# A change to a kernel

A Trainium2 kernel in raw Bass for eight cores. Each change is traced through the code before it is run; then its result is given, and at the end why.

## The inputs

The reference program's inputs, by name, type and shape, before any split over the cores:

~~~text
L0_attn_x: float32 [8, 512, 128]
L0_attn_w_q: float32 [128, 64]
L0_attn_w_k: float32 [128, 64]
L0_attn_w_v1: float32 [128, 64]
L0_attn_w_v2: float32 [64, 128]
L0_ffn_w_gate: int32 [384, 128]
L0_ffn_w_up: int32 [384, 128]
L0_ffn_w_down: int32 [128, 384]
L1_attn_gamma: float32 [128]
L1_attn_beta: float32 [128]
L1_attn_Wq: float32 [128, 1024]
L1_attn_Wv: float32 [128, 1024]
L1_attn_Wr: float32 [128, 1024]
L1_attn_u_bias: float32 [8, 128]
L1_attn_v_bias: float32 [8, 128]
L1_attn_Wout: float32 [1024, 128]
L1_attn_bout: float32 [128]
L1_ffn_w_gate: float32 [352, 128]
L1_ffn_w_up: float32 [352, 128]
L1_ffn_w_down: float32 [128, 352]
L2_attn_w_attn: float32 [128, 384]
L2_attn_w_proj: float32 [128, 128]
L2_attn_embk: float32 [128, 8]
L2_attn_embv: float32 [128, 8]
L2_ffn_w_gate: float32 [352, 128]
L2_ffn_w_up: float32 [352, 128]
L2_ffn_w_down: float32 [128, 352]
L3_attn_Wq_down: float32 [128, 1024]
L3_attn_Wk_down: float32 [128, 1024]
L3_attn_Wv_down: float32 [128, 1024]
L3_attn_Wq_up_c: float32 [64, 4]
L3_attn_Wq_up_e: float32 [64, 4]
L3_attn_Wk_up_c: float32 [64, 4]
L3_attn_Wk_up_e: float32 [64, 4]
L3_attn_Wv_up: float32 [64, 8]
L3_attn_Wc: float32 [128, 128]
L3_ffn_router_w: float32 [128, 8]
L3_ffn_router_b: float32 [8]
L3_ffn_expert_up: float32 [8, 512, 128]
L3_ffn_expert_down: float32 [8, 128, 512]
~~~

## The kernel

This version passes the check below. Parts that the changes do not touch are left out, as marked.

~~~python
from contextlib import ExitStack
import numpy as np
import concourse.bass as bass
from concourse import mybir
F32 = mybir.dt.float32
BF16 = mybir.dt.bfloat16
I32 = mybir.dt.int32
ALU = mybir.AluOpType
ACT = mybir.ActivationFunctionType
AX = mybir.AxisListType
P = 128
D = 128
B, S = 8, 512
NT = S // P
# ... lines 15 to 23 left out
        self.sem, self.step = scope.sem(name), step
    def at(self, n):
        return self.sem, n * self.step
class Slots:
    def __init__(self, scope, name, per):
        self.sem, self.per = scope.sem(name), per
    def at(self, i, n):
        return self.sem, i * self.per + n
# ... lines 32 to 46 left out
    def sb(self, name, shape, dt=F32):
        return self.stack.enter_context(self.nc.sbuf_tensor(self.prefix + name, shape, dt))
# ... lines 49 to 93 left out
        self.peak, self.scale, self.rscale = [m.sb("q_" + s, [P, n // 16]) for s in ("peak", "scale", "rscale")]
WARMING = 4
HN, HD = 16, 8
# ... lines 97 to 105 left out
def split_rest(eng, link, src, parts, rest, made):
# ... lines 107 to 109 left out
    eng.tensor_tensor(parts[2], rest, parts[1], ALU.subtract).then_inc(made.sem, 1)
TERM_ROWS = len(TERMS)
CHUNK = 4
CHUNKS = HN // CHUNK
def send_terms(eng, dram, parts, made, side, sem):
    whole = dram[:, :]
    for j in range(3):
        eng.wait_ge(*made[j])
        for n, of in enumerate(TERMS):
            if of[side] == j:
                dst = bass.AP(whole.tensor, whole.offset + n * HD * HN * S, [[S, HN], [HN * S, HD], [1, S]])
                eng.dma_start(dst, parts[:, j, :]).then_inc(sem, 16)
def load_terms(eng, dst, dram, chunk, sem):
    heads = slice(chunk * CHUNK, (chunk + 1) * CHUNK)
    src = dram[:, chunk * CHUNK * S:(chunk + 1) * CHUNK * S]
    eng.dma_start(dst[0:KR6, heads, :].rearrange("r h t -> r (h t)"), src).then_inc(sem, 16)
def ffn_views(rows):
    return rows[:, 0, 0:HID4P], rows[:, 1, 0:HID4P], rows[:, 2, 0:HC4 * D].rearrange("p (c d) -> p c d", c=HC4)
def layers_0_and_1(nc, w, x_in, kept, x_out):
# ... lines 129 to 136 left out
    KD, HID = 64, 384
    HC = HID // P
    x_all, x_own, hT_all, hT_first, ln_dram = kept.x_all, kept.x_own, kept.hT_all, kept.hT_first, kept.ln_dram
    x_new = lambda i: x_all[:, i, :, :] if i else x_own[:, :, :]
    with ExitStack() as stack:
# ... lines 142 to 147 left out
        wg, wu, wd = [m.sb(n, [P, HID]) for n in ("wg", "wu", "wd")]
        half, eps, table_out = m.sb("half", [P, NT]), m.sb("eps", [P, NT]), m.sb("table_out", [P, 1])
# ... lines 150 to 155 stand in the diff
        th, act_in = m.sb("th", [P, 2, S]), m.sb("act_in", [P, 2, S])
        hT = (m.sb("hT", [P, HC, S]), kept.hT)
# ... lines 158 to 161 left out
        ln = m.sb("ln", [P, 2, NT, D])
# ... lines 163 to 177 left out
        wdn = [z.rearrange("p i t d -> p (i t) d") for z in (xn[:, :, :, :], v[:, :, :, :], ln[:, :, :, :])]
        weff = kept.weff
        q4 = QuantBuffers(m, NT * HID4 // 2)
        xn1, xq, xqT = m.sb("xn1", [P, NT * D]), m.sb("xq", [P, NT * D]), m.sb("xqT", [P, S])
        q_all = m.sb("q_all", [P, S, H])
        top, total1, inv1 = [m.sb(n, [P, 2, GROUP]) for n in ("top", "total1", "inv1")]
        mixT = x_all[:, :, :, :].rearrange("p s t d -> p s (t d)")
        hid1 = projected[:, :, :].rearrange("p n t -> p (n t)")[:, 0:NT * HID4]
        hid1T = q_all[:, :, :].rearrange("p t h -> p (t h)")[:, 0:HC4 * S].rearrange("p (c t) -> p c t", c=HC4)
        pY, pF, pG, pU = [m.ps(n, [P, S]) for n in ("pY", "pF", "pG", "pU")]
        pS, pP = m.ps("pS", [P, 2, S]), m.ps("pP", [P, 2, S])
        x_read = [m.sem(f"x_read{s}") for s in range(B)]
        first_loaded, loaded, pool_set = [m.sem(n) for n in ("first_loaded", "loaded", "pool_set")]
# ... lines 191 to 205 stand in the diff
        FFN1_AT = ((0, 1), (2,), (3,))
        query_bank = lambda n: (pU[:, :], pG[:, :], pS[:, 0, :], pS[:, 1, :])[n % 4]
        mix_bank = lambda k: (pP[:, 1, :], pF[:, :])[k % 2]
        weights1_read, ffn1_read, ffn2_read, rows_read, cleared = [m.sem(n) for n in ("weights1_read", "ffn1_read", "ffn2_read", "rows_read", "cleared")]
# ... lines 210 to 212 left out
        rstd_own, q4_set, xn1_made, making_x, making_weights, xq_made, wq_made = [m.ev(n) for n in ("rstd_own", "q4_set", "xn1_made", "making_x", "making_weights", "xq_made", "wq_made")]
# ... lines 214 to 229 left out
        ffn1_weights, ffn2_weights = ffn_weights(1, wnat1), ffn_weights(2, wnat2)
# ... lines 231 to 254 left out
        with nc.Block() as block:
            @block.sync
            def _(sp):
                sp.dma_start(x_all[:, 0, :, :], of_slot(0)).then_inc(x_read[0], 16)
                for dst, src in first_weights:
                    sp.dma_start(dst, src).then_inc(first_loaded, 16)
                for dst, src in weights:
# ... lines 262 to 271 stand in the diff
                for dst, src in ups_weights:
                    sp.dma_start(dst, src).then_inc(ups_read, 16)
# ... lines 274 to 276 left out
                for s in range(B):
                    sp.wait_ge(*ln_made.at(s, 1))
                    sp.dma_start(ln_rows(s), ln[:, s % 2, :, :]).then_inc(ln_sent[s % 2], 16)
                for sent in ln_sent:
# ... lines 281 to 284 left out
                sp.wait_ge(*lnT_ready.at(B - 1, 1))
                for dst, src in wdn_weights:
                    sp.dma_start(dst, src).then_inc(wdn_read, 16)
                sp.wait_ge(cleared, 16 * 2 * kept.SLOTS)
            @block.gpsimd
            def _(pool):
# ... lines 291 to 296 left out
                for up in (upq[:, :, :, :], upk[:, :, :, :], upv[:, :, :]):
# ... lines 298 to 306 stand in the diff
                    pool.tensor_tensor(sg[:, :], s_out[:, :], g[:, i % 2, :], ALU.mult).then_inc(gated.sem, 1)
                    pool.wait_ge(*gated.at(i, 1))
# ... lines 309 to 317 stand in the diff
                        pool.tensor_tensor(rstd1[:, :], rstd1[:, :], half[:, :], ALU.pow).then_inc(rstd_own.sem, 1)
                roots(0)
# ... lines 320 to 329 stand in the diff
                    pool.tensor_scalar(pair(1)[:, :, :, 0], pair(0)[:, :, :, 1], -1.0, None, ALU.mult).then_inc(ups_turned.sem, 1)
# ... lines 331 to 335 left out
            @block.vector
# ... lines 337 to 380 stand in the diff
                        dve.wait_ge(*s_made.at(i - 1, 1))
# ... lines 382 to 391 left out
                def add_last(i):
                    dve.wait_ge(*gated.at(i, 1))
                    dve.tensor_tensor(x_new(i), x_all[:, i, :, :], tokens(sg[:, :]), ALU.add).then_inc(x_made.sem, 1)
                def gate_out(i):
                    dve.wait_ge(*ffn_tanh.at(i, 1))
# ... lines 397 to 406 stand in the diff
                def lowest(i, t):
                    dve.wait_ge(*scored.at(i, t + 1))
                    dve.tensor_reduce(low[:, i % 2, t:t + 1], pS[:, t % 2, 0:(t + 1) * P], AX.X, ALU.min).then_inc(low_made.sem, 1)
                def quantise_inputs():
                    dve.wait_ge(*q4_set.at(2))
                    for wnat, read, count, making, made in ((wnat1, ffn1_read, len(ffn1_weights), making_weights, wq_made),
                                                            (wnat2, ffn2_read, len(ffn2_weights), making_weights2, w2q_made)):
# ... lines 414 to 418 left out
                    dve.wait_ge(*xn1_made.at(1))
                    yield from quantise(dve, Chain(dve, making_x), q4, xn1[:, :], xq[:, :], NT * D)
                    dve.sem_inc(xq_made.sem, 1)
                def relative_rows():
                    dve.wait_ge(weights1_read, 16 * len(weights1))
                    dve.wait_ge(*rel_ready.at(1))
                    by_head = pG[:, 0:HS].rearrange("p (h j) -> p h j", h=H)
# ... lines 426 to 431 left out
                    dve.tensor_tensor(rel_v[:, :, :], rel[:, :, :], rel_next[:, :, :], ALU.add).then_inc(rel_sum.sem, 1)
                    dve.wait_ge(*rel_sum.at(1))
                    dve.tensor_tensor(rel_v[:, :, :], rel_v[:, :, :], vT[:, :].unsqueeze(2).to_broadcast([P, H, B]), ALU.mult).then_inc(rel_kept.sem, 1)
                def keep_wqq():
                    dve.wait_ge(*wqq_ready.at(2))
                    dve.tensor_copy(wqq[:, GROUP:H, :], tokens(pG[:, :])).then_inc(wqq_kept_dve.sem, 1)
                def keep_relative():
# ... lines 439 to 444 left out
                    dve.tensor_copy(g_bias[:, :], pG[0:HS, H * (2 * B + 1):H * (2 * B + 1) + 1]).then_inc(g_kept.sem, 1)
                def keep_queries(n):
                    dve.wait_ge(*q1_ready.at(n + 1))
                    dve.tensor_scalar(q_all[:, :, n], query_bank(n), C, wqu[:, n:n + 1], ALU.mult, ALU.add).then_inc(q1_kept_dve.sem, 1)
                def keep_positions():
                    dve.wait_ge(*pos_ready.at(1))
                    dve.tensor_scalar(pos_all[:, :], pG[0:HS, :], g_bias[:, :], None, ALU.add).then_inc(pos_biased.sem, 1)
# ... lines 452 to 463 left out
                def drop_late_heads():
                    dve.wait_ge(*pos_spread_dve.at(H // 2))
                    dve.wait_ge(*pos_spread_act.at(H // 2))
                    first = pos[0:HS, 0:BT, :].rearrange("k t h -> k (t h)")
# ... lines 468 to 479 stand in the diff
                dve.wait_ge(loaded, 16 * len(weights))
                for src, dst, factor in zip(wint, (wg, wu, wd), (0.5, 1.0, 0.5)):
                    last = dve.tensor_scalar(dst[:, :], src[:, :], float(np.float32(1.0 / 127.0)), factor, ALU.mult, ALU.mult)
                last.then_inc(ffn_made.sem, 1)
# ... lines 484 to 492 stand in the diff
                        relative_rows()
                    if r == B + 1:
                        for _ in steps:
                            pass
                        gate_last(l)
                        keep_relative()
                        add_last(l)
# ... lines 500 to 538 stand in the diff
                    link = Chain(dve, quantising)
# ... lines 540 to 542 left out
                def hidden1(t):
                    dve.wait_ge(*gate1_tanh.at(t + 1))
                    dve.scalar_tensor_tensor(act_in[:, t % 2, 0:HID4], th[:, t % 2, 0:HID4], 1.0, ffn1_banks[t][0][:, 0:HID4], ALU.add, ALU.mult).then_inc(gate1_made.sem, 1)
                    dve.wait_ge(*gate1_made.at(t + 1))
                    dve.tensor_tensor(hid1[:, t * HID4:(t + 1) * HID4], act_in[:, t % 2, 0:HID4], ffn1_banks[t][1][:, 0:HID4], ALU.mult).then_inc(hid1_made.sem, 1)
# ... lines 548 to 555 left out
                steps = quantise_hidden()
                def quantise_beside1(k, n):
                    for _ in range(n if k >= 3 else 0):
# ... lines 559 to 574 left out
                dve.scalar_tensor_tensor(g1, g_th[:, :], 1.0, pF[:, :], ALU.add, ALU.mult).then_inc(g1_made.sem, 1)
# ... lines 576 to 579 left out
                dve.tensor_tensor(x_out[:, :, :], tokens(g1), x_own[:, :, :], ALU.add).then_inc(x1_made.sem, 1)
                dve.wait_ge(*x1_made.at(1))
            @block.scalar
            def _(act):
                def exps(i, t):
                    act.wait_ge(*low_made.at(i, t + 1))
                    if t >= 2:
                        act.wait_ge(*probT_ready.at(i, t - 1))
                    elif i:
                        act.wait_ge(*probT_ready.at(i - 1, t + 3))
                    n = (t + 1) * P
                    act.activation(prob[:, t % 2, 0:n], pS[:, t % 2, 0:n], ACT.Exp, bias=low[:, i % 2, t:t + 1], scale=-1.0,
                                   accum_out=total[:, i % 2, t:t + 1]).then_inc(exp_made.sem, 1)
                def keep_probT(i, t):
                    act.wait_ge(*probT_ready.at(i, t + 1))
                    if t >= 2:
                        act.wait_ge(*attended.at(i, t - 1))
                    elif i:
# ... lines 598 to 605 stand in the diff
                def keep_lnT(i):
                    act.wait_ge(*lnT_ready.at(i, 1))
                    spread = hT_all[:, :].rearrange("p (t s) -> p t s", s=B)[:, :, i]
                    if i < 2:
                        act.activation(hT_first[:, i, :], pP[:, 0, :], ACT.Identity, bias=betaT[:, :], scale=gammaT[:, :])
                    act.activation(spread, pP[:, 0, :], ACT.Identity, bias=betaT[:, :], scale=gammaT[:, :]).then_inc(lnT_kept.sem, 1)
                def keep_wqq():
                    act.wait_ge(*wqq_ready.at(1))
                    act.copy(wqq[:, 0:GROUP, :], tokens(pU[:, :])).then_inc(wqq_kept_act.sem, 1)
                def keep_wvo(half_of):
                    act.wait_ge(*wvo_ready.at(half_of + 1))
                    act.copy(wvo[:, half_of * S:(half_of + 1) * S], pU[:, :]).then_inc(wvo_kept.sem, 1)
                def keep_queries(n):
                    act.wait_ge(*g_kept.at(1))
                    act.wait_ge(*q1_ready.at(n + 1))
                    act.activation(q_all[:, :, n], query_bank(n), ACT.Identity, bias=wqu[:, n:n + 1], scale=C).then_inc(q1_kept_act.sem, 1)
                def spread_positions(heads):
                    act.wait_ge(*pos_biased.at(1))
                    for n in heads:
# ... lines 625 to 630 stand in the diff
                    i, a, l = r, r - 1, r - 2
                    front, attends = i < B, 0 <= a < B
                    if attends:
                        exps(a, 0)
                        exps(a, 1)
                    if front:
                        act.wait_ge(*q_ready.at(i, 1))
                        act.copy(qT[:, i % 2, :], pG[:, :]).then_inc(q_kept.sem, 1)
                        act.wait_ge(*v_ready.at(i, 1))
                        if i >= 2:
                            act.wait_ge(*attended.at(i - 2, NT))
# ... lines 642 to 659 stand in the diff
                        act.activation(g_th[:, :], pF[:, :], ACT.Tanh).then_inc(ffn_tanh.sem, 1)
                        keep_probT(a, 3)
                    if r == B:
# ... lines 663 to 668 stand in the diff
                        keep_wvo(1)
# ... lines 670 to 683 left out
                def gate1(t):
# ... lines 685 to 687 left out
                    act.activation(th[:, t % 2, 0:HID4], ffn1_banks[t][0][:, 0:HID4], ACT.Tanh).then_inc(gate1_tanh.sem, 1)
# ... lines 689 to 751 left out
            def _(pe):
                def scores(i, t):
                    if t >= 2:
                        pe.wait_ge(*exp_made.at(i, t - 1))
                    elif i:
                        pe.wait_ge(*exp_made.at(i - 1, t + 3))
                    n = (t + 1) * P
                    pe.matmul(pS[:, t % 2, 0:n], qT[:, i % 2, t * P:n], xnT[:, i % 2, 0:n], start=True, stop=True)
                    pe.matmul(pS[:, t % 2, t * P:n], identb[:, :], maskb[:, :], start=False, stop=True,
                              skip_group_check=True).then_inc(scored.sem, 1)
                def turn(i, t):
                    pe.wait_ge(*exp_made.at(i, t + 1))
                    if t >= 2:
                        pe.wait_ge(*probT_kept.at(i, t - 1))
                    elif t == 0 and i >= 2:
                        pe.wait_ge(*lnT_kept.at(i - 2, 1))
                    elif t == 1 and i + 1 < B:
                        pe.wait_ge(*xT_kept.at(i + 1, 1))
                    elif i:
                        pe.wait_ge(*probT_kept.at(i - 1, t + 3))
                    for u in range(t + 1):
                        last = pe.transpose(pP[:, t % 2, u * P:(u + 1) * P], prob[:, t % 2, u * P:(u + 1) * P], ident[:, :])
                    last.then_inc(probT_ready.sem, 1)
                def turn_ln(i):
                    pe.wait_ge(*ln_made.at(i, 1))
# ... lines 777 to 780 left out
                    for t in range(NT):
                        last = pe.transpose(pP[:, 0, t * P:(t + 1) * P], ln[:, i % 2, t, :], ident[:, :])
                    last.then_inc(lnT_ready.sem, 1)
                def turn_x(i):
                    pe.wait_ge(*xn_made.at(i, 1))
# ... lines 786 to 789 left out
                    for t in range(NT):
                        last = pe.transpose(pP[:, 1, t * P:(t + 1) * P], xn[:, i % 2, t, :], ident[:, :])
                    last.then_inc(xT_ready.sem, 1)
                def attend(i, t):
                    pe.wait_ge(*probT_kept.at(i, t + 1))
                    if t == 0 and i:
                        pe.wait_ge(*s_made.at(i - 1, 1))
                    for u in range(t + 1):
# ... lines 798 to 812 stand in the diff
                        pe.wait_ge(*g_made.at(i - 1, 1))
                    for c in range(HC):
                        last = pe.matmul(pF[:, t * P:(t + 1) * P], hT[i % 2][:, c, t * P:(t + 1) * P], wd[:, c * D:(c + 1) * D],
                                         start=(c == 0), stop=(c == HC - 1))
                    if t == NT - 1:
                        last.then_inc(ffn_ready.sem, 1)
                def relative_rows():
                    pe.wait_ge(weights1_read, 16 * len(weights1))
                    pe.wait_ge(*gate_made.at(B - 1, HC))
                    for n in range(H):
                        last = pe.matmul(pG[:, n * B:(n + 1) * B], wr[:, n, :], peT[:, :], start=True, stop=True)
                    last.then_inc(rel_ready.sem, 1)
                def query_products(half_of):
                    if half_of:
                        pe.wait_ge(*rel_made.at(1))
                    else:
                        pe.wait_ge(*h_made.at(B - 1, HC))
# ... lines 830 to 851 left out
                def positions():
                    pe.wait_ge(*g_kept.at(1))
                    pe.matmul(pG[0:HS, :], g_own[:, :], hT_first[:, 0, :], start=True, stop=False)
                    pe.matmul(pG[0:HS, :], g_next[:, :], hT_first[:, 1, :], start=False, stop=True).then_inc(pos_ready.sem, 1)
# ... lines 856 to 887 left out
                for r in ROUNDS:
                    i, a, l = r, r - 1, r - 2
                    front, attends = i < B, 0 <= a < B
                    if attends:
# ... lines 892 to 899 stand in the diff
                        pe.wait_ge(*xT_kept.at(i, 1))
                        if i:
# ... lines 902 to 941 stand in the diff
                        positions()
# ... lines 943 to 951 left out
                    if attends:
                        attend(a, 3)
# ... lines 954 to 1072 left out
def layer2(nc, w, kept, x_in, x_out):
# ... lines 1074 to 1081 left out
    with ExitStack() as stack:
# ... lines 1083 to 1095 left out
        wg, wu, wd = kept.ffn2
# ... lines 1097 to 1100 left out
        stat, mv, rstd = m.sb("stat", [P, NT, 6]), m.sb("mv", [P, NT, 2]), m.sb("rstd", [P, NT])
        xn, xnT = m.sb("xn", [P, NT, D]), m.sb("xnT", [P, S])
# ... lines 1103 to 1112 left out
        th, act_in = m.sb("th", [P, 2, HID4]), m.sb("act_in", [P, HID4])
# ... lines 1114 to 1137 left out
        stats_made = m.ev("stats_made")
        quantising = m.ev("quantising")
        centred, rstd_made, xn_made = m.ev("centred"), m.ev("rstd_made"), m.ev("xn_made")
        xT_ready, xT_kept = m.ev("xT_ready"), m.ev("xT_kept")
        proj_ready = m.ev("proj_ready")
        q_kept = m.ev("q_kept")
        q_split, k_split, k_kept = m.ev("q_split"), m.ev("k_split"), m.ev("k_kept")
        v_kept = m.ev("v_kept")
        xq_made, xqT_ready, xqT_kept = m.ev("xq_made"), m.ev("xqT_ready"), m.ev("xqT_kept")
        gu_ready, gate_tanh, hid_made = m.ev("gu_ready"), m.ev("gate_tanh"), m.ev("hid_made")
# ... lines 1148 to 1194 left out
        with nc.Block() as block:
            @block.sync
            def _(sp):
# ... lines 1198 to 1235 left out
                for k in range(2, HN + LEAD + 2):
                    if 0 <= k - 4 < len(weights3):
                        dst, src = weights3[k - 4]
# ... lines 1239 to 1249 left out
            def _(pool):
# ... lines 1251 to 1274 left out
            def _(dve):
                dve.wait_ge(pool_set, 3)
                def normalise():
# ... lines 1278 to 1313 left out
                steps = quantise_hidden()
                def lowest(n):
# ... lines 1316 to 1364 left out
            def _(act):
# ... lines 1366 to 1398 left out
                def exps(n):
                    h = n // NT
                    act.wait_ge(*low_made.at(n + 1))
                    if n == 0:
                        act.wait_ge(pool_set, 9)
                    if h >= 3 and n % NT == 0:
                        act.wait_ge(*probT_ready.at(NT * (h - 2)))
                        act.wait_ge(*of_head(band_sent, h - 3))
                    act.activation(prob[:, h % 3, at_prob(n):at_prob(n) + k_of(n)], pS[:, n % SB, 0:k_of(n)], ACT.Exp, bias=low[:, n:n + 1], scale=-1.0,
                                   accum_out=total[:, total_at(n):total_at(n) + 1]).then_inc(exp_made.sem, 1)
# ... lines 1409 to 1423 left out
                def gate():
                    act.wait_ge(*ffn_ready.at(1))
                    act.activation(g_th[:, :, :], pA[:, :].rearrange("p (t d) -> p t d", t=NT), ACT.Tanh, scale=0.5).then_inc(g_tanh.sem, 1)
# ... lines 1427 to 1440 left out
            def _(pe):
# ... lines 1442 to 1493 left out
                def scores(n):
                    h, t, k = n // NT, n % NT, k_of(n)
                    if n >= SB:
                        pe.wait_ge(*exp_made.at(n - SB + 1))
                    pe.matmul(pS[:, n % SB, 0:k], qs[:, h, t * P:k], ks[:, h, 0:k], start=True, stop=True)
                    pe.matmul(pS[:, n % SB, t * P:k], identb[:, :], maskb[:, :], start=False, stop=True,
                              skip_group_check=True).then_inc(scored.sem, 1)
                def turn(n):
                    pe.wait_ge(*exp_made.at(n + 1))
                    bank_free(pe, ("item", n))
                    for u in range(n % NT + 1):
                        last = pe.transpose(pT[:, bank_of["item", n], u * P:(u + 1) * P],
                                            prob[:, n // NT % 3, at_prob(n) + u * P:at_prob(n) + (u + 1) * P], ident[:, :])
                    last.then_inc(probT_ready.sem, 1)
                def attend(n):
                    h, t = n // NT, n % NT
                    kept_wait(pe, n)
                    for u in range(t + 1):
                        last = pe.matmul(pY[half_rows(h), t * P:(t + 1) * P], vz[:, u, h, :], probT[:, n % 3, u * P:(u + 1) * P],
                                         start=False, stop=True, skip_group_check=True)
                    last.then_inc(attended.sem, 1)
# ... lines 1515 to 1535 left out
                def down():
                    pe.wait_ge(*hidT_kept.at(HC4))
                    for t in range(NT):
                        for c in range(HC4):
                            rows_of = min(P, HID4 - c * P)
                            last = pe.matmul(pA[:, t * D:(t + 1) * D], hidT[0:rows_of, c, t * P:(t + 1) * P], wd[0:rows_of, c, :],
                                             start=(c == 0), stop=(c == HC4 - 1))
                    last.then_inc(ffn_ready.sem, 1)
# ... lines 1544 to 1578 left out
def layer3(nc, w, kept, x_in, x_out, result, result_sent):
    PIECES = 3
    with ExitStack() as stack:
# ... lines 1582 to 1590 left out
        stat, mv, rstd = m.sb("stat", [P, NT, 6]), m.sb("mv", [P, NT, 2]), m.sb("rstd", [P, NT])
        xn, xnT = m.sb("xn", [P, NT, D]), m.sb("xnT", [P, S])
# ... lines 1593 to 1616 left out
        stats_made = m.ev("stats_made")
        centred, rstd_made, xn_made = m.ev("centred"), m.ev("rstd_made"), m.ev("xn_made")
        xT_ready, xT_kept = m.ev("xT_ready"), m.ev("xT_kept")
# ... lines 1620 to 1622 left out
        v_kept = m.ev("v_kept")
# ... lines 1624 to 1630 left out
        up_ready, hid_made = m.ev("up_ready"), m.ev("hid_made")
# ... lines 1632 to 1651 left out
        with nc.Block() as block:
            @block.sync
            def _(sp):
# ... lines 1655 to 1674 left out
            def _(pool):
# ... lines 1676 to 1692 left out
            def _(dve):
                def normalise():
                    for t in range(NT):
                        last = dve.bn_stats(stat[:, t, :], x_in[:, t, :])
                    last.then_inc(stats_made.sem, 1)
                    dve.wait_ge(*stats_made.at(1))
                    for t in range(NT):
                        last = dve.bn_aggr(mv[:, t, :], stat[:, t, :])
                    last.then_inc(centred.sem, 1)
                    dve.wait_ge(*rstd_made.at(2))
                    for t in range(NT):
                        last = dve.tensor_scalar(xn[:, t, :], x_in[:, t, :], mv[:, t, 0:1], rstd[:, t:t + 1], ALU.subtract, ALU.mult)
                    last.then_inc(xn_made.sem, 1)
# ... lines 1706 to 1867 left out
                def up(e, c):
                    n = e * FC + c
                    if n >= 3:
                        pe.wait_ge(*hid_made.at(n - 2))
                    elif n == 0:
                        pe.wait_ge(*turned.at(1))
                    elif n == 2:
                        pe.wait_ge(*turned.at(2))
                    pe.matmul(up_bank(n), wup[:, e, c * P:(c + 1) * P], xnT[:, :], start=True, stop=True).then_inc(up_ready.sem, 1)
                def down(e, t):
                    if t == 0:
                        pe.wait_ge(*hid_made.at((e + 1) * FC))
                        if e >= 2:
                            pe.wait_ge(*added.at(e - 1))
                    if e == 0 and t == 0:
                        pe.wait_ge(down_loaded, 16)
                    for c in range(FC):
                        last = pe.matmul(down_bank(e)[:, t * D:(t + 1) * D], hid[:, e % 2, c, t * P:(t + 1) * P], wdown[:, e * FC + c, :],
                                         start=(c == 0), stop=(c == FC - 1))
                    if t == NT - 1:
                        last.then_inc(down_ready.sem, 1)
# ... lines 1889 to 1913 left out
                def attend(h):
                    pe.wait_ge(*exp_made.at(PIECES * (h + 1)))
                    for u in range(NT):
                        at = place_of[u]
                        last = pe.matmul(pY[:, h // HH, u * P:S], v_at(u, h), probT[:, h % 3, at:at + S - u * P],
                                         start=(h % HH == 0 and u == 0), stop=(h % HH == HH - 1 and u == NT - 1),
                                         skip_group_check=True)
                    last.then_inc(attended.sem, 1)
# ... lines 1922 to 2012 left out
class Kept:
    def __init__(self, nc, stack, early):
        sb = lambda until, name, shape: until.enter_context(nc.sbuf_tensor(name, shape, F32))
# ... lines 2016 to 2022 left out
        self.x_all = sb(early, "x_all", [P, B, NT, D])
        self.x_own = sb(early, "x_own", [P, NT, D])
        self.hT_all, self.hT_first = sb(early, "hT_all", [P, S * B]), sb(early, "hT_first", [P, 2, S])
        self.ln_dram = nc.dram_tensor("ln_rows", (S * B, D), F32).ap()
    def for_layer3(self, nc, stack):
        sb = lambda until, name, shape: until.enter_context(nc.sbuf_tensor(name, shape, F32))
# ... lines 2029 to 2053 left out
~~~

## The check

Each version is built for the chip and then run in the instruction-level simulator with its race detector on. The run must end, and the outputs must be finite and agree with the reference within bounds. A version can fail by a data race, a semaphore race, a deadlock, NaN or inf, wrong values, a read of memory that it has not written, or a refusal by the build. The simulator fills memory that was never written with NaN and refuses most reads of bytes that still belong to an earlier tile. The race detector takes semaphore waits and drains, with what follows from them, as order. Queue order serves between TensorE's matmuls and transposes, except in the row-tile case below; on another engine it does not order a compute instruction's write after an earlier compute instruction's read, whatever the distance. It also counts as data races, when nothing orders them, two engines on one PSUM bank and 32-partition quadrant, reads included; two matmuls from different row tiles of one tiling mode into one bank and quadrant; and two Pool instructions in which different Q7 cores both read or both write the same 16 partitions, the cores being counted from each operand's start partition. A wait on an engine's compute instruction covers its earlier compute instructions. Most reads of SBUF or PSUM bytes last written under another tensor's name are refused, padding included.

## Change 1, to the kernel above

~~~diff
--- before.py
+++ after.py
@@ -150,6 +150,7 @@
         stat, mv, rstd = m.sb("stat", [P, NT, 6]), m.sb("mv", [P, NT, 2]), m.sb("rstd", [P, NT])
         stat1, mv1, rstd1 = m.sb("stat1", [P, NT, 6]), m.sb("mv1", [P, NT, 2]), m.sb("rstd1", [P, NT])
         rstd12 = m.sb("rstd12", [P, NT])
+        shift, shift12 = m.sb("shift", [P, NT]), m.sb("shift12", [P, NT])
         xn, projected = m.sb("xn", [P, 2, NT, D]), m.sb("projected", [P, 4, S])
         xnT, qT = projected[:, 0:2, :], projected[:, 2:4, :]
         v = m.sb("v", [P, 2, NT, D])
@@ -191,15 +192,15 @@
         products_ready, products_kept, ffn_made = [m.ev(n) for n in ("products_ready", "products_kept", "ffn_made")]
         ln_sent = [m.sem(f"ln_sent{n}") for n in range(2)]
         per = lambda name, n: m.slots(name, n)
-        stats_made, centred, rstd_made, xn_made = per("stats_made", 1), per("centred", 1), per("rstd_made", 2), per("xn_made", 1)
+        stats_made, centred, rstd_made, xn_made = per("stats_made", 1), per("centred", 1), per("rstd_made", 4), per("xn_made", 1)
         xT_ready, xT_kept = per("xT_ready", 1), per("xT_kept", 1)
         q_ready, q_kept, v_ready, v_kept = per("q_ready", 1), per("q_kept", 1), per("v_ready", 1), per("v_kept", 1)
-        gu_ready, gate_tanh, gate_made, h_made = [per(n, HC) for n in ("gu_ready", "gate_tanh", "gate_made", "h_made")]
+        gate_ready, up_ready, gate_tanh, gate_made, h_made = [per(n, HC) for n in ("gate_ready", "up_ready", "gate_tanh", "gate_made", "h_made")]
         scored, low_made, exp_made = per("scored", NT), per("low_made", NT), per("exp_made", NT)
         probT_ready, probT_kept, attended = per("probT_ready", NT), per("probT_kept", NT), per("attended", NT)
         ffn_ready, ffn_tanh, g_made = per("ffn_ready", 1), per("ffn_tanh", 1), per("g_made", 1)
         inv_made, s_made, gated, x_made = per("inv_made", 1), per("s_made", 1), per("gated", 1), per("x_made", 1)
-        stats1_made, centred1, rstd1_made, ln_made = per("stats1_made", 1), per("centred1", 1), per("rstd1_made", 2), per("ln_made", 1)
+        stats1_made, centred1, rstd1_made, ln_made = per("stats1_made", 1), per("centred1", 1), per("rstd1_made", 4), per("ln_made", 1)
         lnT_ready, lnT_kept = per("lnT_ready", 1), per("lnT_kept", 1)
         pT, pO = pP[:, 0, :], pY
         ffn1_banks = ((pG, pU), (pT, pP[:, 1, :]), (pF, pY), (pG, pU))
@@ -262,10 +263,12 @@
                     sp.dma_start(dst, src).then_inc(loaded, 16)
                 for s in range(1, B):
                     sp.dma_start(x_all[:, s, :, :], of_slot(s)).then_inc(x_read[s], 16)
-                for dst, src in ffn1_weights:
-                    sp.dma_start(dst, src).then_inc(ffn1_read, 16)
-                for dst, src in ffn2_weights:
-                    sp.dma_start(dst, src).then_inc(ffn2_read, 16)
+                    if s == 2:
+                        for dst, src in ffn1_weights:
+                            sp.dma_start(dst, src).then_inc(ffn1_read, 16)
+                    if s == 5:
+                        for dst, src in ffn2_weights:
+                            sp.dma_start(dst, src).then_inc(ffn2_read, 16)
                 for dst, src in weights1:
                     sp.dma_start(dst, src).then_inc(weights1_read, 16)
                 sp.wait_ge(*q4_set.at(6))
@@ -298,9 +301,15 @@
                     pool.memset(up, 0.0).then_inc(q4_set.sem, 1)
                 def roots(i):
                     pool.wait_ge(*centred.at(i, 1))
+                    if i:
+                        pool.wait_ge(*xn_made.at(i - 1, 1))
                     pool.tensor_tensor(rstd[:, :], mv[:, :, 1], eps[:, :], ALU.add).then_inc(rstd_made.sem, 1)
                     pool.wait_ge(*rstd_made.at(i, 1))
                     pool.tensor_tensor(rstd[:, :], rstd[:, :], half[:, :], ALU.pow).then_inc(rstd_made.sem, 1)
+                    pool.wait_ge(*rstd_made.at(i, 2))
+                    pool.tensor_tensor(shift[:, :], mv[:, :, 0], rstd[:, :], ALU.mult).then_inc(rstd_made.sem, 1)
+                    pool.wait_ge(*rstd_made.at(i, 3))
+                    pool.tensor_scalar(shift[:, :], shift[:, :], -1.0, None, ALU.mult).then_inc(rstd_made.sem, 1)
                 def gate_and_add(i):
                     pool.wait_ge(*s_made.at(i, 1))
                     pool.wait_ge(*g_made.at(i, 1))
@@ -309,9 +318,15 @@
                     pool.tensor_tensor(x_new(i), x_all[:, i, :, :], tokens(sg[:, :]), ALU.add).then_inc(x_made.sem, 1)
                 def roots_twice(i):
                     pool.wait_ge(*centred1.at(i, 1))
+                    if i:
+                        pool.wait_ge(*ln_made.at(i - 1, 1))
                     pool.tensor_scalar(rstd12[:, :], mv1[:, :, 1], 1 + EPS, EPS ** 2, ALU.mult, ALU.add).then_inc(rstd1_made.sem, 1)
                     pool.wait_ge(*rstd1_made.at(i, 1))
                     pool.tensor_tensor(rstd12[:, :], rstd12[:, :], half[:, :], ALU.pow).then_inc(rstd1_made.sem, 1)
+                    pool.wait_ge(*rstd1_made.at(i, 2))
+                    pool.tensor_tensor(shift12[:, :], mv1[:, :, 0], rstd12[:, :], ALU.mult).then_inc(rstd1_made.sem, 1)
+                    pool.wait_ge(*rstd1_made.at(i, 3))
+                    pool.tensor_scalar(shift12[:, :], shift12[:, :], -1.0, None, ALU.mult).then_inc(rstd1_made.sem, 1)
                     if i == 0:
                         pool.tensor_tensor(rstd1[:, :], mv1[:, :, 1], eps[:, :], ALU.add).then_inc(rstd_own.sem, 1)
                         pool.wait_ge(*rstd_own.at(1))
@@ -320,10 +335,10 @@
                 for r in ROUNDS:
                     if 0 <= r - 2 < B - 1:
                         gate_and_add(r - 2)
+                    if 0 <= r - 2:
+                        roots_twice(r - 2)
                     if r + 1 < B:
                         roots(r + 1)
-                    if 0 <= r - 2:
-                        roots_twice(r - 2)
                 pool.wait_ge(ups_read, 16 * len(ups_weights))
                 for up in (upq, upk):
                     pair = lambda a: up[:, :, a, HD // 2:].rearrange("p g (a b) -> p g a b", b=2)
@@ -337,44 +352,45 @@
             def _(dve):
                 def centre(i):
                     dve.wait_ge(x_read[i], 16)
+                    if i:
+                        dve.wait_ge(*centred.at(i - 1, 1))
                     for t in range(NT):
                         last = dve.bn_stats(stat[:, t, :], x_all[:, i, t, :])
                     last.then_inc(stats_made.sem, 1)
                     dve.wait_ge(*stats_made.at(i, 1))
                     if i:
-                        dve.wait_ge(*rstd_made.at(i - 1, 2))
+                        dve.wait_ge(*rstd_made.at(i - 1, 4))
                     for t in range(NT):
                         last = dve.bn_aggr(mv[:, t, :], stat[:, t, :])
                     last.then_inc(centred.sem, 1)
-                def normalise(i):
-                    dve.wait_ge(*rstd_made.at(i, 2))
-                    if i >= 2:
-                        dve.wait_ge(*xT_ready.at(i - 2, 1))
-                    for t in range(NT):
-                        last = dve.tensor_scalar(xn[:, i % 2, t, :], x_all[:, i, t, :], mv[:, t, 0:1], rstd[:, t:t + 1], ALU.subtract, ALU.mult)
-                    last.then_inc(xn_made.sem, 1)
                 def centre_again(i):
                     dve.wait_ge(*x_made.at(i, 1))
+                    if i:
+                        dve.wait_ge(*centred1.at(i - 1, 1))
+                    if i == 1:
+                        dve.wait_ge(*xn1_made.at(1))
                     for t in range(NT):
                         last = dve.bn_stats(stat1[:, t, :], x_new(i)[:, t, :])
                     last.then_inc(stats1_made.sem, 1)
                     dve.wait_ge(*stats1_made.at(i, 1))
+                    if i:
+                        dve.wait_ge(*rstd1_made.at(i - 1, 4))
                     for t in range(NT):
                         last = dve.bn_aggr(mv1[:, t, :], stat1[:, t, :])
                     last.then_inc(centred1.sem, 1)
-                def normalise_twice(i):
+                def normalise_own():
+                    dve.wait_ge(*rstd_own.at(2))
+                    for t in range(NT):
+                        last = dve.tensor_scalar(xn1[:, t * D:(t + 1) * D], x_own[:, t, :], mv1[:, t, 0:1], rstd1[:, t:t + 1], ALU.subtract, ALU.mult)
+                    last.then_inc(xn1_made.sem, 1)
+                def normalise_last(i):
                     dve.wait_ge(*rstd1_made.at(i, 2))
-                    if i >= 2:
-                        dve.wait_ge(ln_sent[i % 2], 16 * (i // 2))
-                        dve.wait_ge(*lnT_ready.at(i - 2, 1))
+                    dve.wait_ge(ln_sent[i % 2], 16 * (i // 2))
+                    dve.wait_ge(*lnT_ready.at(i - 2, 1))
+                    dve.wait_ge(*ln_made.at(i - 1, 1))
                     for t in range(NT):
                         last = dve.tensor_scalar(ln[:, i % 2, t, :], x_new(i)[:, t, :], mv1[:, t, 0:1], rstd12[:, t:t + 1], ALU.subtract, ALU.mult)
                     last.then_inc(ln_made.sem, 1)
-                    if i == 0:
-                        dve.wait_ge(*rstd_own.at(2))
-                        for t in range(NT):
-                            last = dve.tensor_scalar(xn1[:, t * D:(t + 1) * D], x_own[:, t, :], mv1[:, t, 0:1], rstd1[:, t:t + 1], ALU.subtract, ALU.mult)
-                        last.then_inc(xn1_made.sem, 1)
                 def attention_out(i):
                     dve.wait_ge(*exp_made.at(i, NT))
                     if i:
@@ -397,10 +413,14 @@
                     if i >= 2:
                         dve.wait_ge(*gated.at(i - 2, 1))
                     dve.scalar_tensor_tensor(g[:, i % 2, :], g_th[:, :], 1.0, pF[:, :], ALU.add, ALU.mult).then_inc(g_made.sem, 1)
+                def gate_in(i, c):
+                    dve.wait_ge(*gate_tanh.at(i, c + 1))
+                    if c == 2:
+                        dve.wait_ge(*h_made.at(i, 1))
+                    dve.scalar_tensor_tensor(act_in[:, c % 2, :], th[:, c % 2, :], 1.0, pG[:, :], ALU.add, ALU.mult).then_inc(gate_made.sem, 1)
                 def hidden(i, c):
-                    dve.wait_ge(*gate_tanh.at(i, c + 1))
-                    dve.scalar_tensor_tensor(act_in[:, c % 2, :], th[:, c % 2, :], 1.0, pG[:, :], ALU.add, ALU.mult).then_inc(gate_made.sem, 1)
                     dve.wait_ge(*gate_made.at(i, c + 1))
+                    dve.wait_ge(*up_ready.at(i, c + 1))
                     if i >= 2:
                         dve.wait_ge(*ffn_ready.at(i - 2, 1))
                     dve.tensor_tensor(hT[i % 2][:, c, :], act_in[:, c % 2, :], pU[:, :], ALU.mult).then_inc(h_made.sem, 1)
@@ -468,12 +488,10 @@
                     dve.tensor_tensor(first, first, late[:, :], ALU.mult).then_inc(pos_made.sem, 1)
                 steps = quantise_inputs()
                 def quantise_beside(r, n):
-                    if 2 <= r < B:
-                        for _ in range(n):
-                            next(steps, None)
+                    for _ in range(n if 1 <= r <= B else 0):
+                        next(steps, None)
                 dve.wait_ge(pool_set, 2)
                 centre(0)
-                normalise(0)
                 dve.wait_ge(*products_ready.at(1))
                 dve.tensor_copy(wv[:, :], pY[:, 0:D])
                 dve.tensor_scalar(wqk[:, :], pY[:, D:2 * D], -float(KD) ** -0.5, None, ALU.mult).then_inc(products_kept.sem, 1)
@@ -484,9 +502,6 @@
                 for r in ROUNDS:
                     i, a, l = r, r - 1, r - 2
                     front, attends = i < B, 0 <= a < B
-                    if attends:
-                        lowest(a, 0)
-                        lowest(a, 1)
                     if 0 <= l:
                         attention_out(l)
                     if r == B:
@@ -500,39 +515,45 @@
                         centre_again(l)
                         keep_positions()
                         keep_weights1(0)
-                        normalise_twice(l)
+                        normalise_last(l)
                         keep_weights1(2)
                         for n in (1, 3, 5):
                             keep_queries(n)
                             if n > 1:
                                 spread_positions(range(n - 3, n - 1))
+                    if attends:
+                        lowest(a, 0)
+                    quantise_beside(r, 1)
+                    if attends:
+                        lowest(a, 1)
+                    quantise_beside(r, 2)
+                    if 0 <= l < B - 1:
+                        centre_again(l)
+                    if attends:
+                        lowest(a, 2)
                     if i + 1 < B:
                         centre(i + 1)
-                    quantise_beside(r, 2)
-                    if attends:
-                        lowest(a, 2)
-                    if 0 <= l < B - 1:
-                        centre_again(l)
                     if front:
+                        gate_in(i, 0)
                         hidden(i, 0)
-                    quantise_beside(r, 2)
                     if attends:
                         lowest(a, 3)
                     if r == B:
                         keep_wqq()
-                    if i + 1 < B:
-                        normalise(i + 1)
-                    quantise_beside(r, 2)
+                    quantise_beside(r, 3)
+                    if front:
+                        gate_in(i, 1)
+                    quantise_beside(r, 1)
                     if front:
                         hidden(i, 1)
-                    if 0 <= l < B - 1:
-                        normalise_twice(l)
+                    if l == 0:
+                        normalise_own()
                     quantise_beside(r, 2)
                     if attends:
                         gate_out(a)
                     if front:
+                        gate_in(i, 2)
                         hidden(i, 2)
-                    quantise_beside(r, 2)
                 keep_queries(7)
                 drop_late_heads()
                 def quantise_hidden():
@@ -598,8 +619,23 @@
                         act.wait_ge(*attended.at(i - 1, t + 3))
                     act.copy(probT[:, t % 2, 0:(t + 1) * P], pP[:, t % 2, 0:(t + 1) * P]).then_inc(probT_kept.sem, 1)
                 def gate(i, c):
-                    act.wait_ge(*gu_ready.at(i, c + 1))
+                    act.wait_ge(*gate_ready.at(i, c + 1))
                     act.activation(th[:, c % 2, :], pG[:, :], ACT.Tanh).then_inc(gate_tanh.sem, 1)
+                def normalise(i):
+                    act.wait_ge(*rstd_made.at(i, 4))
+                    if i >= 2:
+                        act.wait_ge(*xT_ready.at(i - 2, 1))
+                    for t in range(NT):
+                        last = act.activation(xn[:, i % 2, t, :], x_all[:, i, t, :], ACT.Identity, bias=shift[:, t:t + 1], scale=rstd[:, t:t + 1])
+                    last.then_inc(xn_made.sem, 1)
+                def normalise_twice(i):
+                    act.wait_ge(*rstd1_made.at(i, 4))
+                    if i >= 2:
+                        act.wait_ge(ln_sent[i % 2], 16 * (i // 2))
+                        act.wait_ge(*lnT_ready.at(i - 2, 1))
+                    for t in range(NT):
+                        last = act.activation(ln[:, i % 2, t, :], x_new(i)[:, t, :], ACT.Identity, bias=shift12[:, t:t + 1], scale=rstd12[:, t:t + 1])
+                    last.then_inc(ln_made.sem, 1)
                 def keep_xT(i):
                     act.wait_ge(*xT_ready.at(i, 1))
                     act.copy(xnT[:, i % 2, :], pP[:, 1, :]).then_inc(xT_kept.sem, 1)
@@ -625,6 +661,7 @@
                         act.activation(pos[0:HS, :, n], pos_all[:, :], ACT.Copy, scale=own_head[:, n:n + 1]).then_inc(pos_spread_act.sem, 1)
                 act.wait_ge(pool_set, 2)
                 act.activation(table_out[:, :], half[:, 0:1], ACT.Tanh)
+                normalise(0)
                 keep_xT(0)
                 act.wait_ge(loaded, 16 * len(weights))
                 for r in ROUNDS:
@@ -642,18 +679,21 @@
                         act.copy(v[:, i % 2, :, :], tokens(pU[:, :])).then_inc(v_kept.sem, 1)
                     if attends:
                         keep_probT(a, 0)
-                        exps(a, 2)
-                        keep_probT(a, 1)
                     if front:
                         gate(i, 0)
+                    if attends:
+                        keep_probT(a, 1)
                     if r == B:
                         keep_wqq()
                     if attends:
-                        exps(a, 3)
-                        keep_probT(a, 2)
+                        exps(a, 2)
+                    if 0 <= l < B - 1:
+                        normalise_twice(l)
                     if front:
                         gate(i, 1)
                     if attends:
+                        exps(a, 3)
+                        keep_probT(a, 2)
                         act.wait_ge(*ffn_ready.at(a, 1))
                         if a:
                             act.wait_ge(*g_made.at(a - 1, 1))
@@ -663,6 +703,8 @@
                         keep_wvo(0)
                     if front:
                         gate(i, 2)
+                    if i + 1 < B:
+                        normalise(i + 1)
                     if r == B + 1:
                         act.wait_ge(*xqT_ready.at(1))
                         act.copy(xqT[:, :], pS[:, 0, :]).then_inc(xqT_kept.sem, 1)
@@ -798,15 +840,20 @@
                         last = pe.matmul(pY[:, t * P:(t + 1) * P], probT[:, t % 2, u * P:(u + 1) * P], v[:, i % 2, u, :],
                                          start=(u == 0), stop=(u == t))
                     last.then_inc(attended.sem, 1)
-                def gate_up(i, c):
+                def gate(i, c):
                     if i == 0 and c == 0:
                         pe.wait_ge(*ffn_made.at(1))
                     if c:
                         pe.wait_ge(*gate_made.at(i, c))
-                    pe.matmul(pG[:, :], wg[:, c * P:(c + 1) * P], xnT[:, i % 2, :], start=True, stop=True)
+                    else:
+                        pe.wait_ge(*q_kept.at(i, 1))
+                    pe.matmul(pG[:, :], wg[:, c * P:(c + 1) * P], xnT[:, i % 2, :], start=True, stop=True).then_inc(gate_ready.sem, 1)
+                def up(i, c):
                     if c:
                         pe.wait_ge(*h_made.at(i, c))
-                    pe.matmul(pU[:, :], wu[:, c * P:(c + 1) * P], xnT[:, i % 2, :], start=True, stop=True).then_inc(gu_ready.sem, 1)
+                    else:
+                        pe.wait_ge(*v_kept.at(i, 1))
+                    pe.matmul(pU[:, :], wu[:, c * P:(c + 1) * P], xnT[:, i % 2, :], start=True, stop=True).then_inc(up_ready.sem, 1)
                 def down(i, t):
                     pe.wait_ge(*h_made.at(i, HC))
                     if t == 0 and i:
@@ -892,8 +939,11 @@
                         if a == 0:
                             pe.wait_ge(*v_kept.at(a, 1))
                             pe.wait_ge(loaded, 16 * len(weights))
+                        down(a, 0)
                         scores(a, 0)
                         scores(a, 1)
+                        down(a, 1)
+                        scores(a, 2)
                     if r == B:
                         relative_rows()
                     if front:
@@ -902,40 +952,41 @@
                             pe.wait_ge(*gate_made.at(i - 1, HC))
                         pe.matmul(pG[:, :], wqk[:, :], xnT[:, i % 2, :], start=True, stop=True).then_inc(q_ready.sem, 1)
                     if attends:
-                        down(a, 0)
-                        down(a, 1)
+                        turn(a, 0)
                     if front:
                         for t in range(NT):
                             last = pe.matmul(pU[:, t * P:(t + 1) * P], xnT[:, i % 2, t * P:(t + 1) * P], wv[:, :], start=True, stop=True)
                         last.then_inc(v_ready.sem, 1)
                     if attends:
-                        turn(a, 0)
-                        scores(a, 2)
                         turn(a, 1)
                     if r == B:
                         query_products(0)
                     if front:
-                        pe.wait_ge(*q_kept.at(i, 1))
-                        pe.wait_ge(*v_kept.at(i, 1))
-                        gate_up(i, 0)
+                        gate(i, 0)
+                        up(i, 0)
                     if attends:
-                        attend(a, 0)
-                        down(a, 2)
-                        attend(a, 1)
                         scores(a, 3)
                     if front:
-                        gate_up(i, 1)
+                        gate(i, 1)
+                    if attends:
+                        down(a, 2)
+                        attend(a, 0)
+                        attend(a, 1)
+                        down(a, 3)
+                        turn(a, 2)
+                    if front:
+                        up(i, 1)
                     if r == B:
                         query_products(1)
                     if attends:
-                        turn(a, 2)
-                        attend(a, 2)
-                        down(a, 3)
                         turn(a, 3)
                     if front:
-                        gate_up(i, 2)
+                        gate(i, 2)
+                        up(i, 2)
                     if r == B:
                         value_products(0)
+                    if attends:
+                        attend(a, 2)
                     if r == B + 1:
                         turn_own()
                         value_products(1)
~~~

### Trace

1. The diff, hunk by hunk.
- Buffers: `shift` and `shift12`, each [P, 4] F32, are added.
- Semaphores: `rstd_made` and `rstd1_made` go from 2 to 4 counts per sequence. `gu_ready` splits into `gate_ready` and `up_ready`, HC = 3 counts each.
- SP: the `ffn1_weights` and `ffn2_weights` loads move in among the x loads.
- Pool: `roots` and `roots_twice` each gain a wait and two ops. `roots_twice(r - 2)` moves before `roots(r + 1)`.
- DVE functions: `normalise` and most of `normalise_twice` go; `normalise_own`, `normalise_last` and `gate_in` appear; the centre functions gain waits.
- DVE rounds: `lowest(a, 0)` and `lowest(a, 1)` move behind `attention_out` and the `r == B` and `r == B + 1` blocks. The quantise steps are spread again.
- ACT: gains `normalise` and `normalise_twice`; `exps(a, 2)`, `exps(a, 3)` and the gates are reordered.
- PE: `gate_up` splits into `gate` (pG) and `up` (pU). `down`, `scores`, `turn` and `attend` are reordered; `scores(a, 2)` now precedes the `r == B` call.

2. Are the new statistics ordered? `roots(i)` makes rstd at counts 4i+1 and 4i+2, and shift at 4i+3 and 4i+4, with a wait between each pair. ACT `normalise(i)` waits for `rstd_made.at(i, 4)`: 4 for i = 0, 16 for i = 3, 32 for i = 7. Each `shift` element is written before ACT reads it. The next overwrite of rstd and shift waits for `xn_made.at(i - 1, 1)`, which ACT raises on its last read. DVE rewrites `mv` only after `rstd_made.at(i - 1, 4)`, and no DVE reader of `mv` remains. `stat` is protected by `centred.at(i - 1, 1)`.

3. The second set: `mv1` is rewritten after `rstd1_made.at(i - 1, 4)`, and for i = 1 also after `xn1_made.at(1)`, which covers `normalise_own`. `rstd12` and `shift12` are rewritten after `ln_made.at(i - 1, 1)`. `ln_made` is incremented by ACT for sequences 0 to 6 and by DVE for 7. DVE's `dve.wait_ge(*ln_made.at(i - 1, 1))` waits for 7 first, so the two incrementing engines are ordered.

4. Are the new ACT operands legal? `bias=shift[:, t:t + 1]` and `scale=rstd[:, t:t + 1]` are [P, 1] SBUF pointers. The Trainium skill's "ScalarE: Activation LUTs" gives scale and bias as immediates or per-partition pointers, applied as one fused multiply-add. The result is x·rstd − mean·rstd, so the formula holds.

5. Can Pool overwrite `x_all[i]` while ACT still reads it in `normalise(i)`? `gate_and_add(i)` waits for `s_made.at(i, 1)`. That follows the attention of sequence i, which follows `xn_made(i)` through `turn_x`, the projections and the scores. The read is ordered first.

6. The FFN split. `gate(i, 0)` waits for `q_kept` before overwriting pG, and `up(i, 0)` for `v_kept` before overwriting pU. Later chunks wait for `gate_made.at(i, c)` and `h_made.at(i, c)`. DVE reads pG only after ACT's `gate_tanh`, so the two engines do not meet on that bank. For `act_in[0]`, chunk 2 waits for `h_made.at(i, 1)`. Chunk 0 of the next sequence follows `down(a, 0)`, which has waited for `h_made.at(a, HC)`, then `gate_ready` and `gate_tanh`. The same `down(a, 0)` protects pU before the V product.

7. A middle round, r = 4 (i = 4, a = 3, l = 2).
- DVE runs `attention_out(2)`, whose `attended.at(2, NT)` came in round 3. `lowest(3, 0)` needs `scored` from `scores(3, 0)`, which PE issues after `down(3, 0)`.
- ACT `exps(3, 0)` then frees PE's `scores(3, 2)`, whose wait is `exp_made.at(i, t - 1)` = `exp_made.at(3, 1)`.
- `centre_again(2)` waits for Pool's `gate_and_add(2)`, whose `g_made(2)` is from round 3. `roots_twice(2)` then frees ACT's `normalise_twice(2)`.
- `hidden(4, 1)` needs `up(4, 1)`, behind `turn(3, 2)`. That turn needs only `exps(3, 2)` and `keep_probT(3, 0)`, both ahead of `gate(4, 1)` on ACT.
- `keep_probT(3, 3)` needs `turn(3, 3)`, which follows `exps(3, 3)` and `keep_probT(3, 1)`. No cycle appears in this round.

8. First rounds: r = 0 has no attention. `normalise(0)` on ACT waits for Pool's `roots(0)`, freed by DVE `centre(0)`, before `keep_xT(0)`. At r = 1, `down(0, 0)` waits for `h_made.at(0, 3)`, raised by `hidden(0, 2)` in round 0. These advance.

9. Round r = B = 8 (a = 7, l = 6, front false). DVE has extra work here. Did moving `lowest` behind it matter? The new DVE order is `attention_out(6)`, then under `if r == B:` the call `relative_rows()`, and only afterwards `lowest(a, 0)`. DVE's `relative_rows` holds `dve.wait_ge(*rel_ready.at(1))`.

10. Who raises `rel_ready`? PE's `relative_rows`, by `last.then_inc(rel_ready.sem, 1)`. In the new PE order this call comes after `down(a, 0)`, `scores(a, 0)`, `scores(a, 1)`, `down(a, 1)` and `scores(a, 2)`. For t = 2, `scores` executes `pe.wait_ge(*exp_made.at(i, t - 1))`, which is `exp_made.at(7, 1)` = 29.

11. Who supplies count 29? ACT's `exps(7, 0)`, which first waits for `low_made.at(7, 1)` = 29. That count comes only from DVE's `lowest(7, 0)`. Sequences 0 to 6 give 28 of each, so no earlier increment can stand in.

12. The cycle closes:
- DVE stands at `rel_ready >= 1`, ahead of `lowest(7, 0)`.
- ACT stands at `low_made >= 29`, ahead of `exps(7, 0)`.
- PE stands at `exp_made >= 29` in `scores(7, 2)`, ahead of `relative_rows`.

Before the change, both sides of this were open: DVE ran `lowest(a, 0)` and `lowest(a, 1)` before `relative_rows`, and PE ran `relative_rows` right after `scores(a, 1)`. Each engine takes its stream in order, so nothing can pass these waits.

13. Could `attention_out(6)` or a left-out line break the cycle? `attention_out(6)` concerns sequence 6 and raises no `low_made`. The printed loop has `lowest(a, 0)` once, after the `r == B` block, and PE's call once, after `scores(a, 2)`.

14. Remaining places: in the same round, `query_products(1)` waits for `rel_made`, behind the same block. The moved SP loads have no wait in front of them in the printed lines. The waits of `quantise` around them are partly left out, and nothing is concluded from that.

15. Weighing: the statistics, the ACT reads and the split gate are closed by printed waits. The three-engine cycle in round 8 does not depend on timing and stands on every schedule. No race is visible before it. The run is expected to stop with DVE, ACT and PE waiting on each other.

Verdict before the run: it deadlocks (chance of passing: 3 in 100).

### Result

The version deadlocked.

~~~text
DeadlockException: Deadlock detected!
simulate(): machine quiescent with 20 timeline(s) still parked — deadlock:
  core 0 I-125: parked on SemWait { wait: SyncWait { sync_type: semaphore, id: 148, ant_name: Some("a_ln_made"), wait_mode: sem_ge_imm, wait_value: Some(7), wait_reg: None }, receive_overhead_ns: 0 }
  core 0 I-1530: parked on SemWait { wait: SyncWait { sync_type: semaphore, id: 133, ant_name: Some("a_low_made"), wait_mode: sem_ge_imm, wait_value: Some(29), wait_reg: None }, receive_overhead_ns: 4 }
  core 0 I-2405: parked on SemWait { wait: SyncWait { sync_type: semaphore, id: 134, ant_name: Some("a_exp_made"), wait_mode: sem_ge_imm, wait_value: Some(29), wait_reg: None }, receive_overhead_ns: 29 }
  core 0 I-312: parked on SemWait { wait: SyncWait { sync_type: semaphore, id: 146, ant_name: Some("a_centred1"), wait_mode: sem_ge_imm, wait_value: Some(7), wait_reg: None }, receive_overhead_ns: 8 }
  core 0 I-932: parked on SemWait { wait: SyncWait { sync_type: semaphore, id: 172, ant_name: Some("a_rel_ready"), wait_mode: sem_ge_imm, wait_value: Some(1), wait_reg: None }, receive_overhead_ns: 7 }
[cut]
~~~

## Trying a fix

Step 12 of the trace found this cycle: `a_rel_ready` 1, `a_low_made` 29 and `a_exp_made` 29 are its DVE, ACT and PE waits. `a_centred1` 7 and `a_ln_made` 7 fit Pool and SP behind it; the list is cut. PE must issue `relative_rows` before `scores(7, 2)`; the DVE order can then stay.

~~~diff
--- before.py
+++ after.py
@@ -944,7 +944,8 @@
                         scores(a, 1)
                         down(a, 1)
-                        scores(a, 2)
                     if r == B:
                         relative_rows()
+                    if attends:
+                        scores(a, 2)
                     if front:
                         pe.wait_ge(*xT_kept.at(i, 1))
~~~

In round 8 PE's `relative_rows` needs only `weights1_read` and `gate_made.at(7, 3)`, both independent of the round's softmax. DVE then reaches `lowest(7, 0)`, ACT gives `exp_made` 29, and `scores(7, 2)` follows. Other rounds keep their order, and no count or buffer changes. The remaining risk is a fault in rounds 8 and 9 that the deadlock hid, above all in left-out waits of `value_products` and `turn_ln`; the printed waits show none. Chance of passing: 82 in 100.

The patched version passed the check.

The run confirms that moving PE's one call opens the cycle and that rounds 8 and 9 end without a reported race; it was not run on a chip. The patch cures the fault and keeps the rest of the change, giving up only the lead of `scores(7, 2)` over `relative_rows`. The cause's "PE must issue" is too strong: by the printed waits, moving DVE's call behind `lowest(7, 0)` and `lowest(7, 1)` would open it too (not run).

## Why change 1 failed

The rule is that each engine takes its stream in order, so a wait blocks the increments after it. Before the change DVE had issued two `lowest` calls ahead of its `relative_rows()`, and PE's matching call stood behind only `scores(a, 0)` and `scores(a, 1)`, which need exponentials of sequence 6. A chip would hang too, since no timing can satisfy these semaphore waits.

The trace in hindsight. Steps 10 to 12 decided it, and they hold. One detail in step 1 is miscounted: `roots` and `roots_twice` each gain three waits, not one (the wait on the earlier reader, and those for counts 2 and 3). Nothing rests on it. Step 7 rests on a left-out line for the `attended.at(2, NT)` wait in `attention_out`, and step 14 for who raises `rel_made`. The first result settled that the run reaches round 8. The pass of the patched version adds that the check finds no race in the statistics, the ACT reads and the split gate of steps 2 to 6, through the rounds after the stop as well.

To carry over. When waits are reordered on several engines, rerun the special rounds such as `r == B`: for each one-off call, list what the consumer engine has not yet issued and check that the producer engine needs none of it before its matching call, either directly or through a third engine, as PE here needed DVE's `lowest(7, 0)` through ACT.
